# A change to a kernel

A Trainium2 kernel in raw Bass. Each change is traced through the code before it is run; then its result is given, and at the end why.

## The inputs

The reference program's inputs, by name, type and shape:

~~~text
L0_attn_a_hidden_states: float32 [2, 1024, 128]
L0_attn_a_Wq: float32 [128, 256]
L0_attn_a_Wk: float32 [128, 256]
L0_attn_a_Wv: float32 [128, 1024]
L0_attn_a_Wo: float32 [1024, 128]
L0_attn_b_rkv_w: float32 [768, 128]
L0_attn_b_out_w: float32 [128, 256]
L0_attn_b_time_decay: float32 [128]
L0_attn_b_time_first: float32 [128]
L0_attn_b_time_decay_rev: float32 [128]
L0_attn_b_time_first_rev: float32 [128]
L0_ffn_wqkv: float32 [2, 128, 1536]
L0_ffn_q_scale: float32 [2, 64]
L0_ffn_k_scale: float32 [2, 64]
L0_ffn_wo: float32 [2, 512, 128]
L0_ffn_ln_g: float32 [2, 128]
L0_ffn_ln_b: float32 [2, 128]
L0_ffn_w1: float32 [2, 128, 682]
L0_ffn_b1: float32 [2, 682]
L0_ffn_w2: float32 [2, 341, 128]
L0_ffn_b2: float32 [2, 128]
~~~

## The kernel

This version passes the check below. Parts that the changes do not touch are left out, as marked.

~~~python
import math
from contextlib import ExitStack
import numpy as np
import concourse.bass as bass
from concourse import mybir
B, N, D = 2, 1024, 128
P = 128
NT = N // P
TOK = B * N
CH = 512
NCH = TOK // CH
LN_EPS = 1e-5
AH, AF, AV = 16, 16, 64
HG = 4
# ... lines 15 to 19 left out
HID = int(D * 4 * 2 / 3)
HC = [(c * P, min(P, HID - c * P)) for c in range(-(-HID // P))]
NG = DEPTH * NT
# ... lines 23 to 35 left out
def shape_constants():
    ident = np.eye(P, dtype=np.float32)
    mean = np.full((P, P), 1.0 / D, np.float32)
# ... lines 39 to 68 left out
def build(nc, t_in, out):
    nc.disable_value_cache = True
    ctx = ExitStack()
    with ctx:
        def sem(name):
            return ctx.enter_context(nc.semaphore(name))
        def at_least(eng, s, value):
            if isinstance(value, int) and value <= 0:
                return
            eng.wait_ge(s, value)
# ... lines 79 to 83 left out
        y0 = sb("y0", [P, B, 1 + N])
# ... lines 85 to 89 left out
        ln_sqr = sb("ln_sqr", [P, 2, CH])
        ln_inv = sb("ln_inv", [P, 2, CH])
        wqkv = sb("wqkv", [P, DEPTH, 3 * INNER])
        mask = sb("mask", [P, NT, P], BF16)
        rot = sb("rot", [P, DEPTH, 4, NT, DH])
        gains = sb("gains", [P, 2, DEPTH, DH])
        dram = nc.dram_tensor("parts_dram", [2, 3, AH * AF, TOK], BF16, kind="Internal").ap()
        ld_x, ld_const = sem("ld_x"), sem("ld_const")
        ld_tab, ld_qkv, tab_done = sem("ld_tab"), sem("ld_qkv"), sem("tab_done")
        set_up, x_turned, x_in = sem("set_up"), sem("x_turned"), sem("x_in")
        ln_added, ln_centred, ln_squared = sem("ln_added"), sem("ln_centred"), sem("ln_squared")
        ln_var, ln_logged, ln_scaled, ln_done = (sem("ln_var"), sem("ln_logged"), sem("ln_scaled"),
                                                 sem("ln_done"))
        st = sem("stored")
        def y0_chunk(c):
            b, h = divmod(c * CH, N)
            return y0[:, b, 1 + h:1 + h + CH]
        def x_chunk(c):
            b, h = divmod(c * CH, N)
            return xT[:, b, h:h + CH]
        def ln_tensor(pe, n):
            base = NCH * n
            def variance(c):
                pe.wait_ge(ln_squared, base + c + 1)
                pe.matmul(ps[c][:, :], mean, ln_sqr[:, c % 2, :], start=True, stop=True).then_inc(ln_var, 1)
            for c in range(NCH):
                x_ready[n](pe, c)
                pe.matmul(ps[4 + c][:, :], centre, x_chunk(c), start=True, stop=True).then_inc(ln_centred, 1)
                if c >= 1:
                    variance(c - 1)
            variance(NCH - 1)
        def ln_scalar(act, n):
            base = NCH * n
            act.preload_act_table_set(EXP_SET)
            def inverse(c):
                act.wait_ge(ln_var, base + c + 1)
                if c >= 2:
                    act.wait_ge(ln_done, base + c - 1)
                act.activation(ln_inv[:, c % 2, :], ps[c][:, :], ACT.Ln, bias=eps_col[:, 0:1])\
                    .then_inc(ln_logged, 1)
                act.wait_ge(ln_logged, base + c + 1)
                act.activation(ln_inv[:, c % 2, :], ln_inv[:, c % 2, :], ACT.Exp, scale=-0.5)\
                    .then_inc(ln_scaled, 1)
            for c in range(NCH):
                act.wait_ge(ln_centred, base + c + 1)
                if c >= 2:
                    act.wait_ge(ln_var, base + c - 1)
                act.activation(ln_sqr[:, c % 2, :], ps[4 + c][:, :], ACT.Square).then_inc(ln_squared, 1)
                if c >= 1:
                    inverse(c - 1)
            inverse(NCH - 1)
        def ln_vector(dve, n):
            if n == 2:
                add_stream(dve)
            for c in range(NCH):
                dve.wait_ge(ln_scaled, NCH * n + c + 1)
# ... lines 146 to 153 stand in the diff
        y_done = sem("y_done")
        a_x = sem("a_x")
        r_x = sem("r_x")
        x_ready = [lambda e, c: e.wait_ge(x_in, c + 1),
                   lambda e, c: e.wait_ge(a_x, 2 * B * NHG),
                   lambda e, c: e.wait_ge(ln_added, c + 1),
                   lambda e, c: e.wait_ge(r_x, c + 1)]
        def load_first(sp):
            for c in range(NCH):
                sp.dma_start(x_tok[:, 4 * c:4 * c + 4, :],
                             t_in["x"].rearrange("b (t p) d -> p (b t) d", p=P)[:, 4 * c:4 * c + 4, :])\
                    .then_inc(ld_x, 16)
                if c == 0:
                    sp.dma_start(square[:, :, :], t_in["square"]).then_inc(ld_const, 16)
                    sp.dma_start(identB[:, :], t_in["identB"]).then_inc(ld_const, 16)
                    sp.dma_start(cols[:, :], t_in["cols"]).then_inc(ld_const, 16)
        def load_tables(sp):
            sp.dma_start(rot[:, 0], t_in["rot"]).then_inc(ld_tab, 16)
            sp.dma_start(rot[:, 1], t_in["rot"]).then_inc(ld_tab, 16)
            sp.dma_start(mask[:, :, :], t_in["mask"]).then_inc(ld_tab, 16)
            for l in range(DEPTH):
                for k, name in enumerate(("q_scale", "k_scale")):
                    sp.dma_start(gains[:, k, l, :], t_in[name][l:l + 1, :].to_broadcast([P, DH]))\
                        .then_inc(ld_tab, 16)
            sp.dma_start(wqkv[:, :, :], t_in["wqkv"].rearrange("l p n -> p l n")).then_inc(ld_qkv, 16)
        def set_constants(pool):
            pool.memset(eps_col[:, 0:1], LN_EPS).then_inc(set_up, 1)
            pool.memset(eps_col[:, 1:2], 0.5 * math.log(SS_SHIFT)).then_inc(set_up, 1)
            pool.memset(eps_col[:, 2:3], 1.0).then_inc(set_up, 1)
            pool.memset(y0[:, :, 0:1], 0.0).then_inc(set_up, 1)
        def scale_tables(pool):
            pool.wait_ge(ld_tab, 16 * (3 + 2 * DEPTH))
            HF = DH // 2
            for l in range(DEPTH):
                for k in range(2):
                    for i, lo, hi, g0 in ((k, 0, DH, 0), (2 + k, 0, HF, HF), (2 + k, HF, DH, 0)):
                        t_ = rot[:, l, i, :, lo:hi]
                        pool.tensor_tensor(t_, t_, gains[:, k, l, g0:g0 + hi - lo].unsqueeze(1)
                                           .to_broadcast([P, NT, hi - lo]), ALU.mult).then_inc(tab_done, 1)
        def turn_input(pe):
            pe.wait_ge(ld_const, 48)
            pe.wait_ge(ld_x, 16 * NCH)
            for c in range(NCH):
                for k in range(4):
                    last = pe.transpose(ps[c][:, k * P:(k + 1) * P], x_tok[:, 4 * c + k, :], ident)
                last.then_inc(x_turned, 1)
        def copy_input(act):
            act.wait_ge(set_up, 4)
            for c in range(NCH):
                act.wait_ge(x_turned, c + 1)
                act.copy(x_chunk(c), ps[c][:, :]).then_inc(x_in, 1)
        with ExitStack() as s0:
            x_tok = sb("x_tok", [P, TOK // P, D], stack=s0)
        start = dict(load_first=load_first, load_tables=load_tables, set_constants=set_constants,
                     scale_tables=scale_tables, turn_input=turn_input, copy_input=copy_input)
        linear_attention(nc, t_in, sb, sem, bank, ps, dram, xT, y0, ident, causal, weight, eps_col,
                         a_x, at_least, y0_chunk, ln_done, lambda eng: normalise(0, eng), start)
        F = ffn_sems(sem)
        def run_ffn(call, n):
            ffn(nc, t_in, sb, ps, F, call, y0, y_done, ident, centre, mean, identB, eps_col, cols, at_least,
                wqkv, mask, rot, ld_tab, ld_qkv, tab_done,
                lambda eng: normalise(n, eng))
        run_ffn(0, 1)
        rwkv(nc, t_in, sb, sem, bank, ps, xT, y0, cols, r_x,
             lambda eng: normalise(2, eng), lambda eng, c: eng.wait_ge(ln_done, 2 * NCH + c + 1))
        run_ffn(1, 3)
        store_out(nc, sb, sem, ps, out, xT, ident, st, add_stream,
                  lambda e, c: e.wait_ge(ln_added, NCH + c + 1))
def store_out(nc, sb, sem, ps, out, xT, ident, st, add_stream, x_ready):
    turned, copied = sem("out_turned"), sem("out_copied")
    with ExitStack() as stack:
        o_tok = sb("o_tok", [P, TOK // P, D], stack=stack)
        with nc.Block() as block:
            @block.tensor
            def _(pe):
                for c in range(NCH):
# ... lines 230 to 235 left out
            def _(act):
                for c in range(0, NCH, 2):
# ... lines 238 to 241 left out
            def _(dve):
                add_stream(dve)
                for c in range(1, NCH, 2):
# ... lines 245 to 247 left out
            def _(sp):
                for c in range(NCH):
# ... lines 250 to 252 left out
                sp.wait_ge(st, 16 * NCH)
def linear_attention(nc, t_in, sb, sem, bank, ps, parts, xT, y0, ident, causal, weight, eps_col,
                     a_x, at_least, y0_chunk, ln_done, normalise, start):
    NV = AV + 1
# ... lines 257 to 259 left out
    PAIR, HALF = 2, P // 2
# ... lines 261 to 286 left out
    with ExitStack() as stack:
# ... lines 288 to 304 left out
        def project_tokens(pe, b, v, at):
            t, r = divmod(v, 3)
            moving = wqk[:, :, :].rearrange("p a n -> p (a n)") if r == 0 else wv[:, (r - 1) * CH:r * CH]
            pe.matmul(at, y0[:, b, 1 + t * P:1 + (t + 1) * P], moving, start=True, stop=True).then_inc(tok_proj, 1)
        def take_tokens(eng, b, v, at):
            t, r = divmod(v, 3)
            eng.wait_ge(tok_proj, UNITS_B * b + v + 1)
            done = tok_by_act if eng is nc.scalar else tok_by_dve
            if r == 0:
                dst = x_ext[:, t].rearrange("p a h f -> p (a h) f")[:, :, 1:XF]
                src = at.rearrange("p (h f) -> p h f", f=AF)
                if eng is nc.scalar:
                    eng.activation(dst, src, ACT.Copy, scale=0.5).then_inc(done, 1)
                else:
                    eng.tensor_scalar(dst, src, 0.5, None, ALU.mult).then_inc(done, 1)
            else:
                copy = eng.copy if eng is nc.scalar else eng.tensor_copy
                copy(values[:, t, 8 * (r - 1):8 * r, 0:AV], at.rearrange("p (h e) -> p h e", h=8)).then_inc(done, 1)
        def tokens_taken(eng, b, v):
            n = b * UNITS_B + v
            eng.wait_ge((tok_by_act, tok_by_dve)[n % 2], n // 2 + 1)
# ... lines 326 to 329 left out
        def features(eng, main, rest_, x, done):
            lead = [list(d) for d in x.ap][:-1]
            for out, (lo, hi) in zip((main, rest_), PARTS_OF):
                own = x[:, :, lo:hi].unsqueeze(3).to_broadcast([P, HG, hi - lo, REACH])
                reach = bass.AP(tensor=x.tensor, offset=x.offset + lo, ap=[*lead, [1, hi - lo], [1, REACH]])
                out = out[:, :, 0:(hi - lo) * REACH].rearrange("p h (i d) -> p h i d", d=REACH)
                last = eng.tensor_tensor(out, own, reach, ALU.mult)
            last.then_inc(done, 1)
        with ExitStack() as early:
            part = sb("part", [P, 4, 3, 2, CH], BF16, early)
            rest = sb("rest", [P, 2, CH], F32, early)
            NQK = 4 * NCH
            with nc.Block() as block:
# ... lines 343 to 364 left out
                def _(pool):
                    start["set_constants"](pool)
                    pool.memset(values[:, :, :, AV:NV], 1.0).then_inc(ones_in, 1)
                    for at in (0, XF):
                        pool.memset(x_ext[:, :, :, :, at:at + 1], 1.0).then_inc(ones_in, 1)
# ... lines 370 to 372 left out
                def _(pe):
                    start["turn_input"](pe)
                    normalise(pe)
                    pe.wait_ge(ld_w, 48)
                    pe.wait_ge(ln_done, NCH)
# ... lines 378 to 381 left out
                    for u in range(NQK):
                        c, g = divmod(u, 4)
                        at_least(pe, r1_done, u - 3)
# ... lines 385 to 390 left out
                def _(act):
# ... lines 392 to 395 left out
                    normalise(act)
# ... lines 397 to 409 left out
                def _(dve):
# ... lines 411 to 414 left out
                    normalise(dve)
                    for u in range(NQK):
                        dve.wait_ge(p1_done, u + 1)
                        at_least(dve, p3_done, u - 1)
# ... lines 419 to 427 left out
        wo = s("a_wo", [P, AH * AV // P, D])
# ... lines 429 to 447 left out
        with nc.Block() as block:
# ... lines 449 to 457 left out
            def _(pool):
                def key_features(n):
                    s_, j, hg = place(n)
                    if j == NT - 1:
                        return
                    b = s_ // NHG
                    pool.wait_ge(x_wrapped, b * NT + j + 1)
                    made = keys_with(n) - 1
                    at_least(pool, updated, made - 1)
# ... lines 467 to 479 left out
            def _(pe):
                def scores(n):
                    s_, j, hg = place(n)
                    if j == 0:
                        pe.wait_ge(stacked[s_ % 2], (s_ // 2 + 1) * (16 * 2 * len(PAIRS)))
                    at_least(pe, squared, n - 1)
                    for h in range(HG):
                        last = pe.matmul(score_bank[n % 2][:, h * P:(h + 1) * P],
                                         k_stack[0:KROWS, s_ % 2, h, j * P:(j + 1) * P],
                                         q_stack[0:KROWS, s_ % 2, h, j * P:(j + 1) * P],
                                         start=True, stop=True, skip_group_check=True)
                    last.then_inc(scored, 1)
                def own_tile(n):
                    s_, j, hg = place(n)
                    pe.wait_ge(masked, n + 1)
                    at_least(pe, y_out, n)
# ... lines 496 to 502 left out
                def earlier_tiles(n):
                    s_, j, hg = place(n)
# ... lines 505 to 523 left out
                def update(n):
                    s_, j, hg = place(n)
# ... lines 526 to 529 left out
                    at_least(pe, state_out, made)
# ... lines 531 to 535 left out
                    for h in range(HG):
                        at = (HG + h % PAIR) * NV
                        last = pe.matmul(state_bank[REST * h:REST * (h + 1), at:at + NV],
# ... lines 539 to 541 left out
                def turn_features(n):
# ... lines 543 to 546 left out
                    at_least(pe, f_main_out, i - 1)
# ... lines 548 to 550 left out
                    at_least(pe, f_rest_out, i - 1)
                    at_least(pe, y_copied, n - 2)
                    pe.transpose(rest_at, rest_q[:, i % 2].rearrange("p h f -> p (h f)"), ident).then_inc(f_rest_turned, 1)
                def turn_y(n):
# ... lines 555 to 557 left out
                    at_least(pe, y_copied, n)
# ... lines 559 to 561 left out
                def output(g, c):
                    if g < 0:
                        return
                    s_, half = divmod(g, 2)
                    if c == 0:
                        pe.wait_ge(ld_wo, 16)
                        pe.wait_ge(y_copied, s_ * NT + (half + 1) * (NT // 2))
                        at_least(pe, a_x, g)
                    last = pe.matmul(out_bank, wo[:, 2 * (s_ % NHG) + c, :],
# ... lines 571 to 577 left out
                for n in range(ALL):
                    s_, j, hg = place(n)
# ... lines 580 to 586 left out
                    if j in (5, 6):
                        output(2 * s_, j - 5)
                    if j in (1, 2):
                        output(2 * s_ - 1, j - 1)
                    if n == ALL // B - 1:
                        pe.wait_ge(y_out, n + 1)
                        pe.wait_ge(f_main_out, queries_with(n))
                        pe.wait_ge(a_x, 2 * s_ + 1)
# ... lines 595 to 604 left out
            def _(act):
                def take_state(n):
                    s_, j, hg = place(n)
# ... lines 608 to 620 left out
                def take_rest(n):
# ... lines 622 to 625 left out
                    at_least(act, y_turned, n - 1)
                    act.activation(f_rest[:, i % 2], rest_at, ACT.Copy, scale=weight[:, 1:2]).then_inc(f_rest_out, 1)
                def square(n):
# ... lines 629 to 631 left out
                    at_least(act, masked, n - 1)
                    act.activation(sq[:, n % 2], score_bank[n % 2].rearrange("p (h n) -> p h n", h=HG),
                                   ACT.Square, bias=eps_col[:, 2:3], scale=0.25).then_inc(squared, 1)
                def copy_y(n):
                    if n < 0:
                        return
                    s_, j, hg = place(n)
                    act.wait_ge(y_turned, n + 1)
                    at_least(act, heads_out, 2 * (s_ - 1) + j // (NT // 2) + 1)
# ... lines 641 to 655 left out
            def _(dve):
                def mask_own(n):
# ... lines 658 to 660 left out
                    at_least(dve, y_summed, n - 1)
# ... lines 662 to 664 left out
                def query_features(n):
                    if n >= ALL or n % NT == 0:
                        return
                    s_, j, hg = place(n)
                    i = queries_with(n)
                    dve.wait_ge(x_wrapped, s_ // NHG * NT + j + 1)
                    at_least(dve, f_rest_turned, i - 2)
                    x = x_ext[:, j, 0, hg * HG:(hg + 1) * HG, :]
                    features(dve, feat_q[:, i % 2], rest_q[:, i % 2], x, fq_in)
                def normalise_tile(n):
# ... lines 675 to 681 left out
                    at_least(dve, y_turned, n - 1)
# ... lines 683 to 685 left out
                def add_heads(g):
                    s_, half = divmod(g, 2)
                    dve.wait_ge(heads_out, g + 1)
                    dst = xT[:, s_ // NHG, half * CH:(half + 1) * CH]
# ... lines 690 to 693 left out
                for n in range(ALL):
                    s_, j, hg = place(n)
# ... lines 696 to 699 left out
                    if j == 7:
                        add_heads(2 * s_)
                    if j == 3 and s_:
                        add_heads(2 * s_ - 1)
# ... lines 704 to 709 left out
def ffn_sems(sem):
    names = """ld_wo ld_w1 ld_w2 set_up h_in qk_done qkv_done qk_squared v_out v_mixed_0 v_mixed_1 ss_in ss_clipped ss_log
        qk_inv qk_rotated qk_summed qk_normed qk_turned q_out k_out sim_done max_done exp_done sum_inv p_normed
# ... lines 713 to 715 left out
def ffn(nc, t_in, sb, ps, S, call, y0, y_done, ident, centre, mean, identB, eps_col, cols, at_least,
        wqkv, mask, rot, ld_tab, ld_qkv, tab_done, normalise):
    G0 = call * NG
    with ExitStack() as stack:
# ... lines 720 to 722 left out
        wo = s("wo", [P, INNER // P, D])
        w1 = s("w1", [P, 2 * HID])
        w2 = s("w2", [P, len(HC), D])
# ... lines 726 to 730 left out
        rot_b = s("rot_b", [P, B, 2 * INNER])
        v_nat = s("v_nat", [P, 2, B, INNER])
        v_mix = s("v_mix", [P, 2, B, INNER])
        qT = s("qT", [P, 2, B, HEADS // 2, P])
        kT = s("kT", [P, 2, B, HEADS // 2, P])
        neg_max = s("neg_max", [P, B, 2, HEADS // 2])
        prob = s("prob", [P, B, HEADS, P])
        p_sum = s("p_sum", [P, B, HEADS])
        p_inv = s("p_inv", [P, B, HEADS])
        probT = s("probT", [P, B, HEADS, P])
        oT = s("oT", [P, 2, HEADS // 2, B, P])
        h2 = s("h2", [P, B, P])
        c_sq = s("c_sq", [P, B * P])
        v_log = s("v_log", [P, B * P])
        v_inv = s("v_inv", [P, B * P])
        normed = s("normed", [P, B * P])
        hn = s("hn", [P, B * P])
        gel = s("gel", [P, len(HC), B * P])
        hid = s("hid", [P, len(HC), B * P])
        BP = B * P
        wqkv_flat = wqkv.rearrange("p l n -> p (l n)")
        rot_flat = rot.rearrange("p l i t d -> p (l i t d)")
        qk_bank = ps[0:2]
        v_bank = ps[2]
        sim_bank = ps[3:5]
        turn_bank = ps[5:7]
        m_bank = ps[7]
        hid_bank = [ps[2], *turn_bank]
        HORDER = (1, 2, 0)
        def slots(eng, stage):
            stage(0, 0, True, False, False, False)
            stage(1, 1, True, True, False, False)
            stage(2, 0, True, True, True, False)
            stage(3, 1, True, True, True, True)
            with eng.Fori(2, NG // 2) as pair:
                stage(eng.snap(pair * 2), 0, True, True, True, True)
                stage(eng.snap(pair * 2 + 1), 1, True, True, True, True)
            stage(NG, 0, False, True, True, True)
            stage(NG + 1, 1, False, False, True, True)
            stage(NG + 2, 0, False, False, False, True)
        def run(on, *calls):
            if on:
                for f, *args in calls:
                    f(*args)
        def known(eng, value):
            return value if isinstance(value, int) else eng.snap(value)
        def cap(value, most):
            return min(value, most) if isinstance(value, int) else value
        def w(eng, name, value):
            total = G0 * PER[name] + value
            at_least(eng, S[name], total)
        PER = dict(h_in=2, qk_done=4, qkv_done=2, qk_squared=4, v_out=2, v_mixed_0=16, v_mixed_1=16, ss_in=2, ss_clipped=2, ss_log=2,
                   qk_inv=2, qk_rotated=2, qk_summed=2, qk_normed=2, qk_turned=4, q_out=2, k_out=2, sim_done=4,
                   max_done=4, exp_done=4, sum_inv=2, p_normed=2, p_turned=4, p_out_lo=2, p_out_hi=2, pv_done=2,
                   o_out_0=1, o_out_1=1, wo_done=1, mid_done=1, h2_in=2, centred=1, squared=1, var_done=1,
                   var_log=1, var_inv=1, normed=1, affine=1, hid_mm=3, gelu_done=3, hid_done=3, w2_done=1)
        def mixed(eng, g, par):
# ... lines 788 to 793 stand in the diff
                def load_wo(l):
                    sp.dma_start(wo[:, :, :], t_in["wo"][l].rearrange("(c p) n -> p c n", p=P))\
                        .then_inc(S["ld_wo"], 16)
                def load_w1(l):
                    sp.dma_start(w1[:, :], t_in["w1"][l]).then_inc(S["ld_w1"], 16)
                def load_w2(l):
                    full = HID // P
                    sp.dma_start(w2[:, 0:full, :], t_in["w2"][l, 0:full * P, :]
                                 .rearrange("(c p) n -> p c n", p=P)).then_inc(S["ld_w2"], 16)
                    sp.dma_start(w2[0:HC[-1][1], full, :], t_in["w2"][l, full * P:HID, :]).then_inc(S["ld_w2"], 16)
                load_wo(0)
                load_w1(0)
                load_w2(0)
                def stage(g, par):
                    w(sp, "v_out", 2 * g + 2)
                    w(sp, "pv_done", 2 * g - 2)
                    for rows, src in ((slice(0, WIN), par), (slice(WIN, P), 1 - par)):
                        sp.dma_start(v_mix[rows, par], v_nat[rows, src]).then_inc(S[f"v_mixed_{par}"], 16)
                last = NT + 2
                for g in range(4):
                    stage(g, g % 2)
                with sp.Fori(2, last // 2) as pair:
                    stage(sp.snap(pair * 2), 0)
                    stage(sp.snap(pair * 2 + 1), 1)
                w(sp, "wo_done", NT)
                sp.wait_ge(S["ld_wo"], 16 * (2 * call + 1))
                load_wo(1)
                w(sp, "hid_mm", 3 * NT)
                sp.wait_ge(S["ld_w1"], 16 * (2 * call + 1))
                load_w1(1)
                w(sp, "w2_done", NT)
                sp.wait_ge(S["ld_w2"], 32 * (2 * call + 1))
                load_w2(1)
                with sp.Fori(last // 2, NG // 2) as pair:
                    stage(sp.snap(pair * 2), 0)
                    stage(sp.snap(pair * 2 + 1), 1)
            @block.tensor
            def _(pe):
                def stage(g, par, on1, on2, on3, on4):
                    if on2:
                        g2, par2 = g - 1, 1 - par
                    if on3:
                        g3, par3 = g - 2, par
                    if on4:
                        g4 = g - 3
                    if on1:
                        layer1 = known(pe, g // NT * (3 * INNER))
                    def project(b, parts=(0, 1, 2)):
                        if b == 0:
                            w(pe, "h_in", 2 * g + 2)
                        if 0 in parts:
                            w(pe, "qk_rotated", 2 * g + b)
                        for k in parts:
                            bank = (*qk_bank, v_bank)[k]
                            if k == 2:
                                w(pe, "v_out", 2 * g + b)
                                if b == 0:
# ... lines 851 to 853 left out
                            last = pe.matmul(bank[:, :], h[:, par, b, :],
                                             wqkv_flat[:, bass.ds(layer1 + k * INNER, INNER)],
                                             start=True, stop=True)
                            last.then_inc(S["qkv_done" if k == 2 else "qk_done"], 1)
                    def similar(b):
# ... lines 859 to 863 left out
                        for half in range(2):
                            pe.matmul(sim_bank[half][:, :].rearrange("p (h n) -> p h n", h=4), identB[:, :],
                                      mask.rearrange("p t n -> p (t n)")[:, bass.ds(off, P)].unsqueeze(1)
# ... lines 867 to 881 left out
                    def turn_qk(b, m):
                        w(pe, "qk_normed", 2 * m + b + 1)
# ... lines 884 to 902 left out
                    def attend(b, m, slot):
# ... lines 904 to 907 left out
                        else:
                            w(pe, "o_out_0", m + 1)
                            if on4:
                                at_least(pe, y_done, G0 + g4 + 1)
# ... lines 912 to 931 left out
                    def take_mean_off():
                        w(pe, "h2_in", 2 * g3 + 2)
                        if on1:
# ... lines 935 to 968 left out
                    run(on1, (project, 0))
                    run(on4, *((hidden, c) for c in HORDER))
                    run(on2, (similar, 0))
                    run(on3, (turn_p, 1, g - 2))
                    run(on4, (down,))
                    run(on1, (project, 1))
                    run(on3, (attend, 1, g - 2, par))
                    run(on2, (turn_qk, 1, g - 1))
                    run(on3, (out_proj,))
                    run(on2, (similar, 1))
                    run(on3, (take_mean_off,))
                    run(on2, (turn_p, 0, g - 1))
                    run(on3, (variance,))
                    run(on1, (turn_qk, 0, g))
                    run(on2, (attend, 0, g - 1, 1 - par))
                normalise(pe)
# ... lines 985 to 989 left out
            def _(act):
                def stage(g, par, on1, on2, on3, on4):
                    if on2:
                        g2, par2 = g - 1, 1 - par
                    if on3:
                        g3, par3 = g - 2, par
                    if on4:
                        g4 = g - 3
                        cols_b1 = [known(act, g4 // NT * (2 * len(HC)) + (COL_B1 + len(HC) + c)) for c in HORDER]
# ... lines 999 to 1004 left out
                    def norms(b, g):
# ... lines 1006 to 1008 left out
                        w(act, "qk_normed", 2 * g + b - 1)
# ... lines 1010 to 1018 left out
                                last = act.activation(prob[:, b, hd, :], sim_bank[half][:, hh * P:(hh + 1) * P],
                                                      ACT.Exp, bias=neg_max[:, b, half, hh:hh + 1],
                                                      accum_out=p_sum[:, b, hd:hd + 1])
                            last.then_inc(S["exp_done"], 1)
                    def square_centred():
                        w(act, "centred", g3 + 1)
                        w(act, "var_done", g3)
                        act.activation(c_sq[:, :], v_bank[:, BP:2 * BP], ACT.Square).then_inc(S["squared"], 1)
                    def inverse_std():
                        w(act, "var_done", g3 + 1)
                        act.activation(v_log[:, :], v_bank[:, 0:BP], ACT.Ln, bias=eps_col[:, 0:1])\
                            .then_inc(S["var_log"], 1)
                        w(act, "var_log", g3 + 1)
                        w(act, "normed", g3)
                        act.activation(v_inv[:, :], v_log[:, :], ACT.Exp, scale=-0.5).then_inc(S["var_inv"], 1)
                    def copy_qk(b, m, slot):
                        w(act, "qk_turned", 4 * m + 2 * b + 1)
                        w(act, "sim_done", 4 * m - 6 + 2 * b)
                        act.copy(qT[:, slot, b, :, :], turn_bank[0][:, :].rearrange("p (c n) -> p c n", n=P))\
                            .then_inc(S["q_out"], 1)
                        w(act, "qk_turned", 4 * m + 2 * b + 2)
                        w(act, "sim_done", 4 * m - 2 + 2 * b)
                        act.copy(kT[:, slot, b, :, :], turn_bank[1][:, :].rearrange("p (c n) -> p c n", n=P))\
                            .then_inc(S["k_out"], 1)
                    def copy_p(b, m):
                        w(act, "p_turned", 4 * m + 2 * b + 1)
                        w(act, "pv_done", 2 * m + b - 1)
                        act.copy(probT[:, b, 0:4, :], turn_bank[0][:, :].rearrange("p (c n) -> p c n", n=P))\
                            .then_inc(S["p_out_lo"], 1)
                    def gelu(i):
                        c = HORDER[i]
                        w(act, "hid_mm", 3 * g4 + i + 1)
                        w(act, "hid_done", 3 * g4 - 2 + i)
                        m = HC[c][1]
                        act.activation(gel[0:m, i, :], hid_bank[c][0:m, BP:2 * BP], ACT.Gelu,
                                       bias=cols[0:m, bass.ds(cols_b1[i], 1)]).then_inc(S["gelu_done"], 1)
                    def copy_o():
                        w(act, "pv_done", 2 * g3 + 1)
                        w(act, "wo_done", g3 - 1)
                        act.copy(oT[:, par3, :, 0, :], m_bank[:, :].rearrange("p (c n) -> p c n", n=P))\
                            .then_inc(S["o_out_0"], 1)
                    run(on1, (square_qk, 0))
                    run(on4, (act.preload_act_table_set, GELU_SET), (gelu, 0), (gelu, 1), (gelu, 2))
                    run(on3, (copy_o,))
                    run(on4, (act.preload_act_table_set, EXP_SET))
                    run(on2, (norms, 1, g - 1))
                    run(on3, (copy_p, 1, g - 2))
                    run(on2, (softmax, 0, (0, 1)))
                    run(on1, (square_qk, 1))
                    run(on2, (copy_qk, 1, g - 1, 1 - par))
                    run(on1, (norms, 0, g))
                    run(on3, (square_centred,))
                    run(on2, (copy_p, 0, g - 1))
                    run(on3, (inverse_std,))
                    run(on2, (softmax, 1, (0, 1)))
                    run(on1, (copy_qk, 0, g, par))
                normalise(act)
# ... lines 1076 to 1089 stand in the diff
                        at4 = known(dve, g4 % NT * P + 1)
                        col_g, col_b, col_b2 = (known(dve, g4 // NT + c) for c in (COL_LN_G, COL_LN_B, COL_B2))
                        cols_b1 = [known(dve, g4 // NT * (2 * len(HC)) + (COL_B1 + c)) for c in HORDER]
                    if on3:
# ... lines 1094 to 1103 stand in the diff
                        if b == 0:
                            mixed(dve, g - 1, 1 - par)
                        dve.tensor_copy(v_nat[:, par, b, :], v_bank[:, :]).then_inc(S["v_out"], 1)
                    def rotate(b, k):
                        if k == 0:
                            w(dve, "qk_turned", 4 * g + 2 * b - 2)
                        w(dve, "qk_squared", 4 * g + 2 * b + k + 1)
                        x = qk_bank[k][:, :].rearrange("p (h d) -> p h d", d=DH)
                        ra = rot_a[:, b, k * INNER:(k + 1) * INNER].rearrange("p (h d) -> p h d", d=DH)
                        rb = rot_b[:, b, k * INNER:(k + 1) * INNER].rearrange("p (h d) -> p h d", d=DH)
                        HF = DH // 2
                        def tab(i, lo, hi):
                            return rot_flat[:, bass.ds(tab1 + (i * NT * DH + lo), hi - lo)]\
                                .unsqueeze(1).to_broadcast([P, HEADS, hi - lo])
                        dve.tensor_tensor(ra, x, tab(k, 0, DH), ALU.mult)
                        dve.tensor_tensor(rb[:, :, 0:HF], x[:, :, HF:DH], tab(2 + k, 0, HF), ALU.mult)
                        last = dve.tensor_tensor(rb[:, :, HF:DH], x[:, :, 0:HF], tab(2 + k, HF, DH), ALU.mult)
                        if k == 1:
                            last.then_inc(S["qk_rotated"], 1)
                    def norms(b, g):
                        w(dve, "qk_squared", 4 * g + 2 * b + 2)
                        w(dve, "ss_log", 2 * g + b - 1)
                        dve.tensor_reduce(ss[:, b, 0, :], qk_sq[:, :].rearrange("p (h d) -> p h d", d=DH),
                                          AX.X, ALU.add).then_inc(S["ss_in"], 1)
                        w(dve, "ss_in", 2 * g + b + 1)
                        dve.tensor_scalar(ss[:, b, 1, :], ss[:, b, 0, :], 1e-24, None, ALU.max)\
                            .then_inc(S["ss_clipped"], 1)
                    def maxima(b):
                        for half in range(2):
                            w(dve, "sim_done", 4 * g2 + 2 * b + half + 1)
                            dve.tensor_reduce(neg_max[:, b, half, :],
                                              sim_bank[half][:, :].rearrange("p (h n) -> p h n", n=P),
                                              AX.X, ALU.max, negate=True).then_inc(S["max_done"], 1)
                    def invert_sums(b, m):
                        w(dve, "exp_done", 4 * m + 2 * b + 2)
                        dve.reciprocal(p_inv[:, b, :], p_sum[:, b, :]).then_inc(S["sum_inv"], 1)
                    def copy_p(b, m):
                        w(dve, "p_turned", 4 * m + 2 * b + 2)
                        dve.tensor_copy(probT[:, b, 4:8, :], turn_bank[1][:, :].rearrange("p (c n) -> p c n", n=P))\
                            .then_inc(S["p_out_hi"], 1)
                    def copy_o():
                        w(dve, "pv_done", 2 * g3 + 2)
                        dve.tensor_copy(oT[:, par3, :, 1, :], m_bank[:, :].rearrange("p (c n) -> p c n", n=P))\
                            .then_inc(S["o_out_1"], 1)
                    def add_attention():
                        w(dve, "wo_done", g3 + 1)
                        at = bass.ds(at3_1, P)
                        dve.tensor_tensor(y1[:, :, at], y0[:, :, at],
                                          m_bank[:, 0:BP].rearrange("p (b n) -> p b n", b=B), ALU.add)\
                            .then_inc(S["mid_done"], 1)
                        w(dve, "mid_done", g3 + 1)
                        w(dve, "centred", g3)
                        shifted(dve, h2, y1, at3, S["h2_in"])
                    def normalise_mid():
                        w(dve, "var_inv", g4 + 1)
                        w(dve, "hid_mm", 3 * g4)
                        dve.tensor_tensor(normed[:, :], v_bank[:, BP:2 * BP], v_inv[:, :], ALU.mult)\
                            .then_inc(S["normed"], 1)
                        w(dve, "normed", g4 + 1)
                        dve.tensor_scalar(hn[:, :], normed[:, :], cols[:, bass.ds(col_g, 1)],
                                          cols[:, bass.ds(col_b, 1)], ALU.mult, ALU.add).then_inc(S["affine"], 1)
                    def gate(i):
                        c = HORDER[i]
                        if i == 0:
                            w(dve, "w2_done", g4)
                        w(dve, "gelu_done", 3 * g4 + i + 1)
                        m = HC[c][1]
                        dve.scalar_tensor_tensor(hid[0:m, c, :], hid_bank[c][0:m, 0:BP],
                                                 cols[0:m, bass.ds(cols_b1[i], 1)],
                                                 gel[0:m, i, :], ALU.add, ALU.mult).then_inc(S["hid_done"], 1)
                    def give_out():
                        w(dve, "h_in", cap(2 * g4 + 4, 2 * NG))
                        w(dve, "w2_done", g4 + 1)
                        at = bass.ds(at4, P)
# ... lines 1178 to 1184 stand in the diff
                    run(on1, (copy_values, 0), (rotate, 0, 0))
                    run(on4, (gate, 0), (gate, 1), (gate, 2))
                    run(on1, (rotate, 0, 1))
                    run(on2, (maxima, 0))
                    run(on4, (give_out,))
                    run(on3, (copy_p, 1, g - 2))
                    run(on1, (norms, 0, g))
                    run(on2, (invert_sums, 0, g - 1))
                    run(on3, (copy_o,))
                    run(on1, (copy_values, 1), (rotate, 1, 0))
                    run(on3, (add_attention,))
                    run(on1, (rotate, 1, 1))
                    run(on2, (copy_p, 0, g - 1), (maxima, 1))
                normalise(dve)
                dve.wait_ge(S["set_up"], 3 * (call + 1))
                dve.wait_ge(tab_done, 6 * DEPTH)
                slots(dve, stage)
# ... lines 1202 to 1208 stand in the diff
                    def scale_qk(b, g):
                        w(pool, "qk_summed", 2 * g + b + 1)
                        w(pool, "qk_inv", 2 * g + b + 1)
                        pool.tensor_tensor(rot_a[:, b, :].rearrange("p (h d) -> p h d", d=DH),
                                           rot_b[:, b, :].rearrange("p (h d) -> p h d", d=DH),
                                           qk_scale[:, b, :].unsqueeze(2).to_broadcast([P, 2 * HEADS, DH]), ALU.mult)\
                            .then_inc(S["qk_normed"], 1)
                    def scale_probs(b, m):
                        w(pool, "sum_inv", 2 * m + b + 1)
# ... lines 1218 to 1232 stand in the diff
    HALVES = N // CH
    R, K, V = range(3)
    MOST = 40.0
    def pair(k):
        return bank[:, 2 * k:2 * k + 2, :]
    home = {(K, 0): 0, (K, 1): 1, (V, 0): 2, (R, 0): 3, (R, 1): 3, (R, 2): 3, (R, 3): 3, (K, 2): 0, (V, 1): 2,
            (K, 3): 1, (V, 2): 2, (V, 3): 2}
    groups = list(home)
    names = """ld_w ld_out projected const_in max_scanned apart clipped kept_in first_in gate_in values_new values_old
        den_scanned num_scanned bot_in top_in gated log_in inv_in mixed out_done""".split()
    S = {n: sem("r_" + n) for n in names}
    with ExitStack() as stack:
        def s(name, shape, dt=F32):
            return sb("r_" + name, shape, dt, stack)
        w_in = s("w_in", [P, 6 * D])
        w_out = s("w_out", [P, 2, D])
        decay = s("decay", [P, 2])
        rise = s("rise", [P, 2])
        room = s("room", [P, 2])
        most = s("most", [P, 1])
        open_ = s("open", [P, NSEQ, N])
        mx = s("mx", [P, 2, 1 + N])
        apart = s("apart", [P, 2, N])
        ex = s("ex", [P, 2, 3, N])
        E1S, E2S, E2 = range(3)
        ev = s("ev", [P, 2, 2, N])
        num = s("num", [P, 2, 1 + N])
        den = s("den", [P, 2, 1 + N])
        bot = s("bot", [P, 2, N])
        mixed = s("mixed", [P, NSEQ, N])
        def in_time(what, q):
            flat = pair(home[what, q]).rearrange("p h n -> p (h n)")
            return flat if q % 2 == 0 else flat[:, ::-1]
        def wait_projected(eng, what, q):
            eng.wait_ge(S["projected"], HALVES * (groups.index((what, q)) + 1))
        with nc.Block() as block:
            @block.sync
            def _(sp):
                sp.dma_start(w_in[:, :], t_in["r_w"]).then_inc(S["ld_w"], 16)
                sp.dma_start(w_out[:, :, :], t_in["r_out"].rearrange("(c p) n -> p c n", p=P))\
                    .then_inc(S["ld_out"], 16)
            @block.tensor
            def _(pe):
                normalise(pe)
                pe.wait_ge(S["ld_w"], 16)
                y_ready(pe, NCH - 1)
                for what, q in groups:
                    b, d = divmod(q, 2)
                    if what == K and q >= 2:
                        pe.wait_ge(S["apart"], q - 1)
                    if what == V and q >= 1:
                        pe.wait_ge(S["values_old"], q)
                    if what == R and q >= 1:
                        pe.wait_ge(S["gate_in"], q)
                    at = (3 * d + what) * D
                    for h in range(HALVES):
                        pe.matmul(pair(home[what, q])[:, h, :], w_in[:, at:at + D],
                                  y0[:, b, 1 + h * CH:1 + (h + 1) * CH], start=True, stop=True)\
# ... lines 1291 to 1301 left out
            def _(act):
                normalise(act)
# ... lines 1304 to 1341 left out
            def _(dve):
                normalise(dve)
# ... lines 1344 to 1427 left out
def _columns(inputs):
    cols = np.zeros((P, COLS), np.float32)
    for at, name in ((COL_LN_G, "L0_ffn_ln_g"), (COL_LN_B, "L0_ffn_ln_b"), (COL_B2, "L0_ffn_b2")):
        cols[:, at:at + DEPTH] = np.asarray(inputs[name]).T
# ... lines 1432 to 1439 left out
def kernel(**inputs):
# ... lines 1441 to 1450 left out
    out = nc.dram_tensor("out", (B, N, D), F32, kind="ExternalOutput").ap()
# ... lines 1452 to 1454 left out
~~~

## The check

Each version is built for the chip and then run in the instruction-level simulator with its race detector on. The run must end, and the outputs must be finite and agree with the reference within bounds. A version can fail by a data race, a semaphore race, a deadlock, NaN or inf, wrong values, a read of memory that it has not written, or a refusal by the build. The simulator fills memory that was never written with NaN and refuses most reads of bytes that still belong to an earlier tile.

## Change 1, to the kernel above

~~~diff
--- before.py
+++ after.py
@@ -146,8 +146,10 @@
                 dve.tensor_tensor(y0_chunk(c), ps[4 + c][:, :], ln_inv[:, c % 2, :], ALU.mult)\
                     .then_inc(ln_done, 1)
             dve.wait_ge(ln_done, NCH * (n + 1))
+        def ln_gpsimd(pool, n):
+            pool.wait_ge(ln_done, NCH * (n + 1))
         def normalise(n, eng):
-            {nc.tensor: ln_tensor, nc.scalar: ln_scalar, nc.vector: ln_vector}[eng](eng, n)
+            {nc.tensor: ln_tensor, nc.scalar: ln_scalar, nc.vector: ln_vector, nc.gpsimd: ln_gpsimd}[eng](eng, n)
         def add_stream(dve):
             for c in range(NCH):
                 dve.tensor_tensor(x_chunk(c), x_chunk(c), y0_chunk(c), ALU.add).then_inc(ln_added, 1)
@@ -788,6 +790,9 @@
             if isinstance(g, int) and g < 0:
                 return
             w(eng, f"v_mixed_{par}", g * 16 + (32 if par == 0 else 16))
+        def shifted(eng, out, buf, at, s_):
+            eng.tensor_copy(out[0:D // 2], buf[0:D // 2, :, bass.ds(at + 1, P)]).then_inc(s_, 1)
+            eng.tensor_copy(out[D // 2:D], buf[D // 2:D, :, bass.ds(at, P)]).then_inc(s_, 1)
         with nc.Block() as block:
             @block.sync
             def _(sp):
@@ -1076,14 +1081,10 @@
                 slots(act, stage)
             @block.vector
             def _(dve):
-                def shifted(eng, out, buf, at, s_):
-                    eng.tensor_copy(out[0:D // 2], buf[0:D // 2, :, bass.ds(at + 1, P)]).then_inc(s_, 1)
-                    eng.tensor_copy(out[D // 2:D], buf[D // 2:D, :, bass.ds(at, P)]).then_inc(s_, 1)
                 def stage(g, par, on1, on2, on3, on4):
                     if on2:
                         g2, par2 = g - 1, 1 - par
                     if on1:
-                        at1 = known(dve, g % NT * P)
                         tab1 = known(dve, g // NT * (4 * NT * DH) + g % NT * DH)
                     if on4:
                         g4 = g - 3
@@ -1094,10 +1095,6 @@
                         g3, par3 = g - 2, par
                         at3 = known(dve, g3 % NT * P)
                         at3_1 = known(dve, at3 + 1)
-                    def take_in():
-                        at_least(dve, y_done, G0 + g - 3)
-                        w(dve, "qkv_done", 2 * g - 2)
-                        shifted(dve, h[:, par], y0, at1, S["h_in"])
                     def copy_values(b):
                         w(dve, "qkv_done", 2 * g + b + 1)
                         w(dve, "pv_done", 2 * g - 3 + b)
@@ -1178,7 +1175,6 @@
                         dve.scalar_tensor_tensor(y0[:, :, at], m_bank[:, 0:BP].rearrange("p (b n) -> p b n", b=B),
                                                  cols[:, bass.ds(col_b2, 1)], y1[:, :, at], ALU.add, ALU.add)\
                             .then_inc(y_done, 1)
-                    run(on1, (take_in,))
                     run(on4, (normalise_mid,))
                     run(on2, (norms, 1, g - 1))
                     run(on3, (invert_sums, 1, g - 2))
@@ -1202,7 +1198,15 @@
             @block.gpsimd
             def _(pool):
                 def stage(g, par, on1, on2, on3, on4):
-                    def sum_halves(b):
+                    if on1:
+                        at1 = known(pool, g % NT * P)
+                    def take_in():
+                        at_least(pool, y_done, G0 + g - 3)
+                        w(pool, "qkv_done", 2 * g - 2)
+                        w(pool, "qk_normed", 2 * g - 1)
+                        shifted(pool, h[:, par], y0, at1, S["h_in"])
+                        w(pool, "h_in", 2 * g + 2)
+                    def sum_halves(b, g):
                         w(pool, "qk_rotated", 2 * g + b + 1)
                         pool.tensor_tensor(rot_b[:, b, :], rot_a[:, b, :], rot_b[:, b, :], ALU.add)\
                             .then_inc(S["qk_summed"], 1)
@@ -1218,15 +1222,18 @@
                         pool.tensor_tensor(prob[:, b], prob[:, b],
                                            p_inv[:, b, :].unsqueeze(2).to_broadcast([P, HEADS, P]), ALU.mult)\
                             .then_inc(S["p_normed"], 1)
+                    run(on1, (take_in,))
+                    run(on2, (sum_halves, 1, g - 1))
                     run(on3, (scale_probs, 1, g - 2))
                     run(on2, (scale_qk, 1, g - 1))
-                    run(on1, (sum_halves, 0))
+                    run(on1, (sum_halves, 0, g))
                     run(on2, (scale_probs, 0, g - 1))
-                    run(on1, (scale_qk, 0, g), (sum_halves, 1))
+                    run(on1, (scale_qk, 0, g))
                 pool.memset(kT[:, 1], 0.0).then_inc(S["set_up"], 1)
                 pool.memset(v_nat[:, 1], 0.0).then_inc(S["set_up"], 1)
                 pool.memset(y1[:, :, 0:1], 0.0).then_inc(S["set_up"], 1)
                 pool.wait_ge(S["set_up"], 3 * (call + 1))
+                normalise(pool)
                 slots(pool, stage)
 def rwkv(nc, t_in, sb, sem, bank, ps, xT, y0, cols, r_x, normalise, y_ready):
     NSEQ = 2 * B
~~~

### Trace

**Step 1. The hunks in order.**
- Hunk 1 adds `ln_gpsimd`, one wait on `ln_done`, and an `nc.gpsimd` key in `normalise`.
- Hunk 2 lifts `shifted` to the scope of `ffn`, so two engines can call it.
- Hunk 3 removes `shifted` and `at1` from the vector stage.
- Hunk 4 removes `take_in` from vector, with its `y_done` and `qkv_done` waits.
- Hunk 5 removes its call.
- Hunk 6 adds `at1` and `take_in` on gpsimd: it reads `y0`, writes `h[:, par]`, waits on `y_done`, `qkv_done`, `qk_normed` and `h_in`, and increments `h_in`. `sum_halves` gains an argument `g`.
- Hunk 7 puts `take_in` first, moves `sum_halves(1)` from the end of stage g to stage g+1, and adds `normalise(pool)` before `slots`.

**Step 2. Names and operands.** `shifted` stands before `nc.Block()`, so vector's `add_attention` and gpsimd's `take_in` both resolve it. `at1` is made under `if on1`, and `take_in` runs only under `on1`. `tab1` does not use `at1`. The new operands `y0` and `h` are outside the `ps` banks: `y0` comes from `sb`, and `h` feeds `pe.matmul` as the stationary operand, so it is SBUF. GpSimd's lack of a PSUM port does not matter here. The declaration of `h` is left out. The copies keep partitions 0–63 and 64–127 in place, so each Q7 core works in its own 16 partitions.

**Step 3. Is `y0` complete at the first read?** `ln_vector` increments `ln_done` four times per norm. Call 0 has n = 1: `pool.wait_ge(ln_done, 8)`. Call 1 has n = 3: 16. Norms 0 and 2 account for the other fours, so each value needs all of its own norm's chunks. Column 0 comes from `pool.memset(y0[:, :, 0:1], 0.0)`, in an earlier block. Vector's `normalise` does not depend on gpsimd in this block, so this wait ends.

**Step 4. `y0` written back and read in the second layer.** `take_in(g)` waits for `G0 + g - 3`, hence the write-backs of tiles 0 to g-4.
- g = 0, call 0: -3, skipped. Call 1: 13, already reached at 16.
- g = 8: needs tile 0, count 1; the wait is for 5.
- g = 15: reads tile 7 and the last column of tile 6, needs count 8; the wait is for 12.

The other direction: may `give_out` overwrite a tile gpsimd still reads? Tile g4 is read by `take_in(g4)` and, for its last column, by `take_in(g4+1)`. `w(dve, "h_in", cap(2 * g4 + 4, 2 * NG))` asks for exactly both; at g4 = 15 the cap gives 32, all of them. The increments sit on the copies themselves, so they mean completion. Both directions are ordered across the engines.

**Step 5. `h` reuse.** `take_in(g)` overwrites the half read by `project` of g-2. Each project ends with part k = 2, which increments `qkv_done`, twice a stage; stages 0 to g-2 give 2g-2, the value waited for. Matmuls complete in program order, so the q and k matmuls have ended too. `project(0)` waits `h_in` 2g+2, both copies. At g = 2 the numbers are 2 and 6.

**Step 6. Gpsimd's waits on itself.** Before `take_in(g)`, its queue has issued `scale_qk` for both halves up to g-2 and for half 0 of g-1: 2(g-1)+1 = 2g-1, the value of the `qk_normed` wait. At g = 0 it is -1 in call 0 and 31 of 32 in call 1. At g = 1 it is 1, at g = 15 it is 29. The `h_in` wait of 2g+2 follows both increments. Neither can wait for a later instruction, and no printed line on another engine increments either semaphore.

**Step 7. The moved `sum_halves(1)`.** Stage 0 skips it, stage 1 runs it for g = 0, and stage NG = 16 runs it for 15, so all 16 occur. Its order against half 0 stays (0,g-1), (1,g-1), (0,g), so `qk_summed` 2g+b+1 in `scale_qk` still names the right sum. It waits `qk_rotated` 2g, from vector stage g-1. Does vector overwrite `rot_a[:, 1]` or `rot_b[:, 1]` early? `rotate(1, 0)` waits `qk_turned` 4g; the tensor engine's `turn_qk(1, g-1)` first waits `qk_normed` 2g, from gpsimd's `scale_qk`, later than the sum. The buffers hold.

**Step 8. Can the queues lock?** Gpsimd reaches stage g after `scale_qk(0, g-1)`, which needs `qk_inv` from scalar's `norms(0, g-1)` in stage g-1. `take_in(g)` then needs `give_out` of g-4, in vector stage g-1. That one waits `h_in` 2g-4, from `take_in(g-3)`, and `w2_done` from tensor stage g-1, whose `turn_p(1, g-3)` is fed by gpsimd's `scale_probs` in stage g-1. Nothing there waits for `take_in(g)`. In stage g, tensor's `turn_qk(1, g-1)` needs gpsimd's sum, and its scale, which follows `scale_probs(1, g-2)`; that needs `sum_inv` from vector, issued near the head of vector's stage, before `copy_values(0)`. Vector's `normalise_mid` and `norms` ahead of it rest on stage g-1 work. No cycle shows among the printed lines.

**Step 9. Order lost on vector.** Vector no longer waits on its own `y_done`. `add_attention` reads `y0` that `give_out` wrote eight tiles before; the Trainium skill's Vector page says the drain does not make such a read safe. The path is now `take_in(g3)`, which waited `y_done` g3-3, then `h_in`, `project`, out projection and `w(dve, "wo_done", g3 + 1)`. It covers tile g3-8. `copy_values` has its own `qkv_done` wait.

**Step 10. Order lost on tensor.** `h_in` used to say that vector stage g-1 had ended. Which bank could have leaned on it? `qk_bank` has `qk_rotated` 2g. `v_bank` has `v_out` 2g, yet also holds the centred values that `normalise_mid` reads in vector stage g. Old `take_in` ran before `normalise_mid`, so `h_in` never covered that read; lines 851 to 853, left out, stand where such a wait would be. `m_bank` has `o_out_0` and `y_done` before `attend(1)`. The other waits of `attend` and `similar` are left out, and those banks' last readers include scalar, which the old `h_in` did not cover either.

**Step 11. Weighing.** No printed line fails. The riskiest new access is gpsimd's read of `y0` beside vector's in-place write, closed by the `h_in` wait in `give_out` one way and `at_least(pool, y_done, G0 + g - 3)` the other. The residual risk is a tensor-side order formerly carried by `h_in` through unseen lines. The forecast is that the version passes.

Verdict before the run: it passes the check (chance of passing: 86 in 100).

### Result

The version passed the check. It also gave the right result on a Trainium2 chip.

## Why change 1 passed

A near version failed with a data race:

~~~text
RaceCondition: Single-core race (core 0)
WRITE(y0) without proper synchronization with prior op READ(y0) which is Pool instruction #160, but this WRITE is only synchronized with Pool instructions through #156.
Prior Instruction I-11330 :  PL TensorCopy wait:S[f_set_up]>=3 out=[dt.float32@h_0_set:[[512, 64], [1, 256]]] in=[dt.float32@y0_set+1:[[2050, 64], [1025, 2], [1, 128]]]  update:S[f_h_in]++1
Current Instruction I-9617 : DVE TensorTensor wait:S[ln_scaled]>=5 out=[dt.float32@y0_set+1:[[2050, 128], [1, 512]]] in=[dt.float32@bank_set+2048:[[4096, 128], [1, 512]], dt.float32@ln_inv_set:[[1024, 128], [1, 512]]] op=AluOpType.mult  update:S[ln_done]++1
~~~

From that version to this one:

~~~diff
--- before.py
+++ after.py
@@ -147,6 +147,8 @@
                     .then_inc(ln_done, 1)
             dve.wait_ge(ln_done, NCH * (n + 1))
+        def ln_gpsimd(pool, n):
+            pool.wait_ge(ln_done, NCH * (n + 1))
         def normalise(n, eng):
-            {nc.tensor: ln_tensor, nc.scalar: ln_scalar, nc.vector: ln_vector}[eng](eng, n)
+            {nc.tensor: ln_tensor, nc.scalar: ln_scalar, nc.vector: ln_vector, nc.gpsimd: ln_gpsimd}[eng](eng, n)
         def add_stream(dve):
             for c in range(NCH):
@@ -1202,5 +1204,7 @@
                         at_least(pool, y_done, G0 + g - 3)
                         w(pool, "qkv_done", 2 * g - 2)
+                        w(pool, "qk_normed", 2 * g - 1)
                         shifted(pool, h[:, par], y0, at1, S["h_in"])
+                        w(pool, "h_in", 2 * g + 2)
                     def sum_halves(b, g):
                         w(pool, "qk_rotated", 2 * g + b + 1)
@@ -1230,4 +1234,5 @@
                 pool.memset(y1[:, :, 0:1], 0.0).then_inc(S["set_up"], 1)
                 pool.wait_ge(S["set_up"], 3 * (call + 1))
+                normalise(pool)
                 slots(pool, stage)
 def rwkv(nc, t_in, sb, sem, bank, ps, xT, y0, cols, r_x, normalise, y_ready):
~~~

The easiest place to break was the first `take_in`. `ffn` forms `y0` in `ln_vector` on the vector engine, and `take_in` now copies from `y0` on gpsimd, a queue that used to have no part in the norm. `normalise(pool)` before `slots(pool, stage)` leads to `pool.wait_ge(ln_done, NCH * (n + 1))`: 8 in call 0, 16 in call 1.

The near version lacks `ln_gpsimd` and that call. Its message names a DVE write of `y0` that waits `S[ln_scaled]>=5`, chunk 0 of norm 1, against a Pool `TensorCopy` of `y0_set+1` into `h_0_set`, that waits only `S[f_set_up]>=3`. That is the first `take_in` of call 0, free to read before the norm has written. In the old code `take_in` stood on vector, behind `normalise(dve)` with its closing `dve.wait_ge(ln_done, NCH * (n + 1))`.

The deciding rule, that engines are ordered only by semaphores, is in the Trainium skill's architecture page, and the message applies it. What the `qk_normed` and `h_in` waits prevent one by one was not run.

The trace in hindsight. The forecast was right. Step 3 decided it: four increments per norm make 8 and 16, so `y0` is whole before gpsimd reads it. Step 2 is false where it says "so each Q7 core works in its own 16 partitions": cores are counted from the operand's start, so in the copy that starts at partition 64, cores 0 to 3 serve 64 to 127, which cores 4 to 7 serve in a copy that starts at 0. Step 6 recounts correctly (2g-1, 31, 29) but shows only that the waits end, not what they order between cores. Step 10 rested on left-out lines 851 to 853; the pass settles that doubt, and the lock doubt of step 8, for the simulator, and the chip's right result agrees.

To carry over. When a copy moves to another engine, list every wait the old queue had passed before it that orders what the copy reads or writes, a norm's closing wait included, and find each order on the new queue, directly or through another engine. On Pool, also count the Q7 cores from each operand's start partition.
